# A change to a kernel

A Trainium2 kernel in raw Bass. Each change is traced through the code before it is run; then its result is given, and at the end why.

## The inputs

From the reference program:

~~~python
kernel_name = 'mk_gnn_ffn_d2_gnn_r8_1ed52c'
~~~

The reference program's inputs, by name, type and shape:

~~~text
x: float32 [6250, 256]
src: int32 [106250]
dst: int32 [106250]
edge_weight: float32 [106250]
L0_gnn_W6: float32 [256, 256]
L0_gnn_b6: float32 [256]
L0_gnn_W7: float32 [256, 256]
L0_gnn_b7: float32 [256]
L0_gnn_Wp: float32 [256, 256]
L0_gnn_bp: float32 [256]
L0_ffn_Wr: float32 [256, 8]
L0_ffn_br: float32 [8]
L0_ffn_W1: float32 [8, 256, 512]
L0_ffn_b1: float32 [8, 512]
L0_ffn_W2: float32 [8, 512, 256]
L0_ffn_b2: float32 [8, 256]
L0_ffn_gamma: float32 [256]
L0_ffn_beta: float32 [256]
L1_gnn_W1: float32 [256, 256]
L1_gnn_b1: float32 [256]
L1_gnn_W2: float32 [256, 256]
L1_gnn_b2: float32 [256]
L1_ffn_gate_w: float32 [256, 8]
L1_ffn_gate_b: float32 [8]
L1_ffn_w1: float32 [8, 256, 1024]
L1_ffn_b1: float32 [8, 1024]
L1_ffn_w2: float32 [8, 1024, 256]
L1_ffn_b2: float32 [8, 256]
~~~

## The kernel

This version passes the check below. Parts that the changes do not touch are left out, as marked.

~~~python
import concourse.bass as bass
from concourse import mybir
from contextlib import ExitStack
N = 6250
D = 256
NE = 106250
P = 128
NT = -(-N // P)
NP = NT * P
LAST = N - (NT - 1) * P
U = 7
VR = 4
RL = 4 * U
GROUPS = ((0, 2), (2, 4), (4, 5), (5, 6), (6, 7))
NI = NT // U
KC = D // P
ROW1 = D + 4
Q = 4
RS_ = 8
# ... lines 20 to 23 left out
NC = -(-(-(-NE // P)) // 16) * 16
NGR = NC // Q
AHEAD = 4
# ... lines 27 to 34 left out
FIRST, LAP = 6, 12
assert FIRST + LAP * NI + 4 + U <= NBT
NG = -(-NE // (P * P)) * P // Q
BK = 4
# ... lines 39 to 51 left out
DONE = [max(0, ((g - 7) * 242) >> 10) for g in range(NGR)]
READY = [min([g for g in range(NGR) if DONE[g] > t], default=NGR) for t in range(NT)]
TAIL = min(t for t in range(NT) if READY[t] + AHEAD >= NGR)
EARLY = {READY[t] + AHEAD: t for t in range(TAIL)}
# ... lines 56 to 59 left out
    def __init__(self, sem, base=0):
        self.sem, self.base, self.k, self.i, self.per = sem, base, 0, None, 0
# ... lines 62 to 76 left out
def gnn_ffn(nc, x, src, dst, edge_weight, W6, b6, W7, b7, Wp, bp, Wr, br, W1a, b1a, W2a, b2a, gamma, beta,
            G1, g1, G2, g2, gate_w, gate_b, w1, b1, w2, b2, out):
    f32, i32, u32, i16, bf16 = (mybir.dt.float32, mybir.dt.int32, mybir.dt.uint32, mybir.dt.int16, mybir.dt.bfloat16)
    ALU, ACT, AX, ENG = mybir.AluOpType, mybir.ActivationFunctionType, mybir.AxisListType, mybir.EngineType
# ... lines 81 to 87 left out
    tab4 = nc.dram_tensor("tab4", [NP, D], f32).ap()
# ... lines 89 to 94 left out
    with ctx:
        def sb(name, shape, dt=f32):
            return ctx.enter_context(nc.sbuf_tensor(name, shape, dt))
        def sem(name):
            return ctx.enter_context(nc.semaphore(name))
        X = sb("X", [P, NT * D])
        ACC = sb("ACC", [P, (NT + 1) * D])
        WORK = sb("WORK", [P, 14912])
        SRC = sb("SRC", [P, EC], i32)
        DST = sb("DST", [P, EC])
        EW = sb("EW", [P, EC])
        NRM = sb("NRM", [P, EC])
        XIN = sb("XIN", [P, U * D])
        XT = sb("XT", [P, U * D])
        WA = sb("WA", [P, KC * D])
        WBC = sb("WBC", [P, 2 * KC * D])
        BA = sb("BA", [P, D])
# ... lines 112 to 116 left out
        ONE = sb("ONE", [P, P])
# ... lines 118 to 126 left out
        RS = sb("RS", [P, NT])
        SD = sb("SD", [P, NT])
        DINV = sb("DINV", [P, NT])
# ... lines 130 to 133 left out
        SSQ = sb("SSQ", [P, NT])
        NRV = sb("NRV", [P, NT])
# ... lines 136 to 138 left out
        DIX = sb("DIX", [P, Q])
        DRX = sb("DRX", [P, Q])
        PRD = sb("PRD", [P, 4 * Q])
        DRT = sb("DRT", [P, 4 * Q])
        DRI = sb("DRI", [P, 4 * Q])
# ... lines 144 to 149 left out
        ZERO = sb("ZERO", [P, 1])
# ... lines 151 to 163 left out
        PS = [PSA[:, b * 512:(b + 1) * 512] for b in range(8)]
# ... lines 165 to 206 left out
        TU = WORK[:, 2 * U * D:3 * U * D]
        H7T = [WORK[:, 5376 + k * KC * GT:5376 + (k + 1) * KC * GT] for k in range(2)]
        HID = [XIN, XT]
        RUN, RSM = [XIN[:, k * D:(k + 1) * D] for k in range(2)], XIN[:, 2 * D:2 * D + NT]
        RSL, NEG = XIN[:, 3 * D:3 * D + 1], XIN[:, 3 * D + 1:3 * D + 2]
        SFT = [WORK[:, 8960 + k * KC * GT:8960 + (k + 1) * KC * GT] for k in range(2)]
        FT = [WORK[:, 8960 + k * D:8960 + (k + 1) * D] for k in range(BK)]
# ... lines 214 to 219 stand in the diff
        XG = [WORK[:, RS_ * Q * ROW1 + k * D:RS_ * Q * ROW1 + (k + 1) * D] for k in range(2)]
        W1S = WORK[:, 0:2 * KC * F0]
        W2S = WORK[:, 2048:2048 + 2 * FC0 * D]
        XT0 = WORK[:, 4096:4096 + KC * GT]
        H0 = WORK[:, 5888:5888 + 2 * FC0 * GT]
        B2P = ACC[:, 0:2 * D]
# ... lines 226 to 251 left out
        s_x, s_e, s_w, s_par = sem("x_loaded"), sem("edges_loaded"), sem("weights_loaded"), sem("parameters_loaded")
# ... lines 253 to 263 left out
        s_dost, s_accz, s_zf = sem("degree_column_stored"), sem("sums_cleared"), sem("slots_cleared")
# ... lines 265 to 268 left out
        s_mm, s_od, s_stg = sem("product_ready"), sem("product_taken"), sem("tile_stored")
        s_st = [sem(f"stores_of_batch_{k}") for k in range(2)]
        s_put = sem("tile_staged")
        s_free, s_tick = sem("groups_summed"), sem("ticks")
        s_row = [sem(f"rows_gathered_{q}") for q in range(RS_)]
        s_rx = [sem(f"first_rows_gathered_{q}") for q in range(PX)]
        s_sel, s_mx = sem("selection_ready"), sem("selection_more")
        s_p, s_pe = sem("sums_ready"), sem("sums_more")
        s_vx, s_sums = sem("further_window_steps"), sem("layer_summed")
        s_ri, s_rr = sem("wide_group_indices"), sem("wide_group_rows")
        s_rp, s_rs = sem("wide_group_products"), sem("wide_group_roots")
        s_span = sem("windows_ready")
        s_prd, s_dr = sem("degree_products_ready"), sem("degree_roots_ready")
        s_nm, s_scl = sem("norms_ready"), sem("selection_scaled")
        s_u2, s_rd = sem("second_product"), sem("rows_redone")
# ... lines 284 to 297 stand in the diff
        s_b1 = sem("second_biases_loaded")
        s_nid = sem("numbers_ready")
# ... lines 300 to 308 left out
        s_dv = sem("vector_steps")
        dve = Count(s_dv)
        block = ctx.enter_context(nc.Block())
        TAB1, TAB2, TAB3, TAB4 = range(4)
# ... lines 313 to 326 left out
        def wait_rows(engine, layer, g):
            if in_x(layer, g):
                engine.wait_ge(s_rx[slot_of(layer, g)], 16 * Q * (g // ROUND + 1))
            else:
                engine.wait_ge(s_row[slot_of(layer, g)], 16 * Q * (turn_of(layer, g) // RS_ + 1))
# ... lines 332 to 337 left out
        def window_count(engine, g):
            return nc.values_load_multi_w_load_instructions(
                EXTRA[0:1, bass.ds(g, 1)], engines=(engine,), min_val=0, max_val=NP // W,
                skip_runtime_bounds_check_because="a count of windows of nodes")[1][0]
# ... lines 342 to 344 left out
        def sums(t):
            return ACC[:, t * D:(t + 1) * D]
        def turned(n):
            return 2 if n == 1 else BK
        def early_f(t):
# ... lines 350 to 359 stand in the diff
            return PS[t % BK][:, 0:D]
        def slot_6(t):
# ... lines 362 to 368 left out
        def counts_of(v, j):
            first, end = GROUPS[j]
# ... lines 371 to 381 left out
        def load_edges(engine, into, edges):
            nb, blk = NE // (P * P), P * P
            rr, tail = (NE - nb * blk) // P, NE % P
# ... lines 385 to 391 left out
        def _(sp):
# ... lines 393 to 401 left out
            def store_table(k, tab):
                for i in range(NI):
                    b = i % 2
                    for u in range(U):
                        t = U * i + u
                        sp.wait_ge(s_put, NT * k + t + 1)
                        sp.dma_start(tab[t * P:(t + 1) * P, 0:D], sums(t) if k >= TAB3 else stage(t)).then_inc(s_st[b], 16)
                    if i:
                        sp.wait_ge(s_st[1 - b], stores_before(k, 1 - b) + 16 * U * ((i - 1) // 2 + 1))
                        sp.sem_inc(s_stg, U)
                sp.wait_ge(s_st[0], stores_before(k, 0) + 16 * U * 4)
                sp.sem_inc(s_stg, U)
            def tile_landed(k, t):
                sp.wait_ge(s_st[t % 2], stores_before(k, t % 2) + 16 * (t // 2 + 1))
                sp.sem_inc(s_stg, 1)
            def store_tiles(k, tab):
                for t in range(NT):
                    if 2 <= t <= TAIL:
                        tile_landed(k, t - 2)
# ... lines 421 to 427 stand in the diff
                    sp.wait_ge(s_st[b], stores_before(k + 1, b))
                sp.sem_inc(s_stg, NT - TAIL)
            redone = sp.alloc_register("redone_rows")
            sp.reg_mov(redone, 1)
            def store_redone(tab):
                with sp.If(window_count(ENG.SP, NG + 1) > 0):
                    with sp.Fori(0, NT) as t:
                        sp.wait_ge(s_rd, sp.snap(redone))
                        sp.sem_inc(s_tick, 1)
                        sp.dma_start(tab[ts(t, P), 0:D], REDO_Y).then_inc(s_rs, 16)
                        sp.reg_add(redone, redone, 1)
                    sp.nop()
            sp.wait_ge(s_metad, 32)
            sp.dma_start(META.rearrange("p (r c) -> p r c", r=2),
                         meta_d.rearrange("(a r) c -> a r c", a=1).to_broadcast([P, 2, EC])).then_inc(s_metal, 16)
            sp.dma_start(WA[:, :].rearrange("p (k d) -> p k d", k=KC),
                         W6.rearrange("(k p) d -> p k d", p=P)).then_inc(s_w, 16)
            for sb_t, dr in ((BA, b6), (BC, bp), (GAM, gamma), (BET, beta)):
                sp.dma_start(sb_t[:, :], dr.rearrange("(a d) -> a d", a=1).to_broadcast([P, D])).then_inc(s_par, 16)
            sp.dma_start(GBS[:, :], gate_b.rearrange("(a d) -> a d", a=1).to_broadcast([P, E1])).then_inc(s_par, 16)
# ... lines 448 to 458 left out
            for k in range(CLEAR):
                sp.dma_start(slots_x[k * 16 * P:(k + 1) * 16 * P, :].rearrange("(t p) d -> p t d", p=P),
                             FILL[:, :].rearrange("p (a d) -> p a d", a=1).to_broadcast([P, 16, ROW1])).then_inc(s_zf, 16)
# ... lines 462 to 468 left out
            sp.dma_start(DIB[:, 0:NP], degrees_d[0:1, :].to_broadcast([P, NP])).then_inc(s_dibd, 16)
            with nc.allow_non_contiguous_dma(reason="6272 elements, once"):
                sp.dma_start(CNT[:, :], degrees_d[1:2, :].rearrange("a (t p) -> p (a t)", p=P)).then_inc(s_cld, 16)
            def load_rows_again():
                sp.wait_ge(s_free, 4 + 2 * ROUND)
# ... lines 474 to 477 left out
            sp.wait_ge(s_sums, 1)
            for sb_t, dr in ((WB, W7), (WC, Wp)):
                sp.dma_start(sb_t.rearrange("p (k d) -> p k d", k=KC),
                             dr.rearrange("(k p) d -> p k d", p=P)).then_inc(s_w, 16)
# ... lines 482 to 485 left out
            for k, e in enumerate(chosen):
                sp.dma_start(W1S[:, k * KC * F0:(k + 1) * KC * F0].rearrange("p (k f) -> p k f", k=KC),
                             W1a[bass.ds(e, 1), :, :].rearrange("e (k p) f -> p (e k) f", p=P)).then_inc(s_fw, 16)
                with nc.allow_non_contiguous_dma(reason="512 elements, once"):
                    sp.dma_start(B1S[:, k * FC0:(k + 1) * FC0],
                                 b1a[bass.ds(e, 1), :].rearrange("e (f p) -> p (e f)", p=P)).then_inc(s_fw, 16)
            for k, e in enumerate(chosen):
                sp.dma_start(W2S[:, k * FC0 * D:(k + 1) * FC0 * D].rearrange("p (k f) -> p k f", k=FC0),
                             W2a[bass.ds(e, 1), :, :].rearrange("e (k p) f -> p (e k) f", p=P)).then_inc(s_fl, 16)
# ... lines 495 to 505 stand in the diff
                             w1[e].rearrange("(k p) f -> p k f", p=P)).then_inc(s_lw[k], 16)
                sp.dma_start(W2L[:, k * FC1 * D:(k + 1) * FC1 * D].rearrange("p (k f) -> p k f", k=FC1),
                             w2[e].rearrange("(k p) f -> p k f", p=P)).then_inc(s_lw[k], 16)
                sp.dma_start(B2L[k][:, :], b2[e:e + 1, :].to_broadcast([P, D])).then_inc(s_lw[k], 16)
            for i in range(NI):
# ... lines 511 to 517 left out
            sp.wait_ge(s_tt, 4 * NT)
            load_expert(0)
            for k in range(RL // U):
                sp.wait_ge(s_sct[k], 16 * U * len(range(k, NI, RL // U)))
# ... lines 522 to 533 left out
        def _(po):
# ... lines 535 to 569 left out
            def hold(semaphore, value):
                po.wait_ge(semaphore, value)
                po.sem_inc(s_tick, 1)
            turn = po.alloc_register("wide_turn")
# ... lines 574 to 587 left out
            def table_stored(k):
                po.wait_ge(s_stg, NT * (k + 1))
            po.memset(EWO[:, :], 1.0).then_inc(s_ewo, 1)
            po.memset(DEGROW, 0.0).then_inc(s_accz, 1)
# ... lines 592 to 606 left out
            table_stored(TAB2)
            po.wait_ge(s_sums, 1)
            gather_edges(1, tab2, D)
            gather_wide(tab2, D)
            table_stored(TAB3)
# ... lines 612 to 617 stand in the diff
            gather_wide(tab4, D)
            po.wait_ge(s_zf, 16 * CLEAR)
# ... lines 620 to 630 left out
            po.wait_ge(s_by, 16 * NI)
            po.wait_ge(s_out, 16 * (NI + 1))
# ... lines 633 to 651 left out
        def _(pe):
# ... lines 653 to 701 left out
            pe.wait_ge(s_w, 16)
            more, turn = pe.alloc_register("more_windows"), pe.alloc_register("wide_rows")
# ... lines 704 to 720 left out
            def gate_node(n):
                if n < NT + KC:
                    pe.wait_ge(s_lc, n + 1)
                for c in range(KC):
                    last = pe.matmul(slot_g(n), XG[n % 2][:, c * P:(c + 1) * P] if n < NT + KC else ONE[:, :],
                                     GWS[:, c * EM:(c + 1) * EM], start=(c == 0), stop=(c == KC - 1))
                last.then_inc(s_gate, 1)
            def gate_step(g):
                n, turn = divmod(g, 3)
                if turn == 1 and n < NT + KC:
# ... lines 731 to 755 stand in the diff
                        last = pe.transpose(PS[0][:, c * P:(c + 1) * P], REDO[:, c * P:(c + 1) * P], IDN[:, :])
# ... lines 757 to 763 stand in the diff
                    wait_rows(pe, layer, g)
                    if layer == 0:
                        pe.wait_ge(s_scl, g + 1)
                    else:
                        pe.wait_ge(s_sel, NGR * (layer - 1) + g + 1)
# ... lines 769 to 784 stand in the diff
                            pe.wait_ge(s_rr, pe.snap(turn))
                            pe.nop()
                            pe.reg_add(turn, turn, 16 * Q)
                            with pe.Fori(0, extra):
                                pe.wait_ge(s_mx, pe.snap(more))
# ... lines 790 to 797 stand in the diff
                if t >= turned(n):
                    pe.wait_ge(s_ft, NT * n + t - turned(n) + 1)
# ... lines 800 to 818 stand in the diff
            pe.wait_ge(s_put, NT * (TAB2 + 1))
            sum_edges(1)
            def third_up(i):
                pe.wait_ge(s_ft, NT + U * (i + 1))
# ... lines 823 to 843 left out
            pe.wait_ge(s_w, 48)
# ... lines 845 to 905 left out
            pe.matmul(PS[7][:, 0:2], ONE[0:1, :], SM[0:1, 120:122], start=True, stop=True).then_inc(s_wabp, 1)
            pe.wait_ge(s_fw, 64)
            for i in range(NI):
                up_products(i)
                if not i:
# ... lines 911 to 920 stand in the diff
                if j:
                    pe.wait_ge(s_pos, j)
                pe.wait_ge(s_oh, j + 1)
                pe.matmul(gate_of(j)[:, 256:256 + b - a], TRI[:, :], counts_of(OH, j), start=True, stop=False)
                pe.matmul(gate_of(j)[:, 256:256 + b - a], ONE[:, :], counts_of(CUM, j), start=False, stop=True)\
# ... lines 926 to 929 left out
            for t in range(NT):
                if t + BK - 1 < NT:
                    turn_sums(t + BK - 1, 3)
                pe.wait_ge(s_ft, NT * 3 + t + 1)
# ... lines 934 to 990 left out
        def _(ac):
# ... lines 992 to 1004 left out
            def normalise_first(t):
                if t >= 2 * U and t % U == 0:
                    ac.wait_ge(s_stg, t - U)
                ac.activation(stage(t), X[:, t * D:(t + 1) * D], ACT.Identity, bias=NMR[:, t:t + 1],
                              scale=RS[:, t:t + 1]).then_inc(s_put, 1)
            ac.activation(SM[0:1, 126:127], EPSL[0:1, :], ACT.Sqrt)
            for b in range(NBT):
# ... lines 1012 to 1014 left out
                for j in range(HB - PB):
                    k, c = b % 2 * HB + j, HB * b + j
                    last = ac.activation(LOWW[:, k * LOW:(k + 1) * LOW], LO[:, k * LOW:(k + 1) * LOW], ACT.Copy,
                                         scale=EW[:, c:c + 1])
# ... lines 1019 to 1031 left out
            def roots(g):
                h = slice(Q * (g % 4), Q * (g % 4 + 1))
                ac.wait_ge(s_prd, g + 1)
                ac.activation(DRT[:, h], PRD[:, h], ACT.Sqrt, bias=EPSD[:, :]).then_inc(s_dr, 1)
            def scale_selection(g):
                ac.wait_ge(s_nm, g + 1)
                for j in range(Q):
                    part = SEL[g % NS][:, j * P:(j + 1) * P]
                    last = ac.activation(part, part, ACT.Copy, scale=NRM[:, Q * g + j:Q * g + j + 1])
                last.then_inc(s_scl, 1)
# ... lines 1042 to 1057 stand in the diff
                scale_selection(g)
            for g in range(NGR):
                if g + 3 < NGR:
                    roots(g + 3)
# ... lines 1062 to 1073 stand in the diff
            ac.reg_mov(turn, 1)
            with ac.If(window_count(ENG.Activation, NG) > 0):
                with ac.Fori(0, NGR) as g:
                    with ac.If(window_count(ENG.Activation, g) > 0):
                        ac.wait_ge(s_rp, ac.snap(turn))
                        ac.activation(DRT[:, 0:Q], PRD[:, 0:Q], ACT.Sqrt, bias=EPSD[:, :]).then_inc(s_rs, 1)
# ... lines 1080 to 1089 stand in the diff
            def copy_batch(i):
                if i >= 2:
                    ac.wait_ge(s_u3, 4 * (i - 1))
                for u in range(U):
                    copy_turned(by_block(SFT[i % 2])[:, :, u * P:(u + 1) * P], U * i + u, 1)
            for i in range(2):
                copy_batch(i)
            for n in range(4 * NI):
# ... lines 1098 to 1101 left out
                ac.activation(H7T[i % 2][:, fo * GT + hf * (GT // 2):fo * GT + (hf + 1) * (GT // 2)],
                              PS[n % 3][:, 0:GT // 2], ACT.Relu, bias=B7C[:, fo:fo + 1]).then_inc(s_h7, 1)
# ... lines 1104 to 1127 left out
            def deviation_of_tiles(n, u0, u1):
                ac.wait_ge(s_v7, n)
                ac.activation(NR7[:, u0:u1].rearrange("p (u a) -> p u a", a=1),
                              MV7[:, 2 * u0:2 * u1].rearrange("p (u c) -> p u c", c=2)[:, :, 1:2],
                              ACT.Sqrt, bias=EPSL[:, :]).then_inc(s_d7, 1)
# ... lines 1133 to 1135 left out
            for i in range(1, NI):
                copy_rows(i)
                deviation_of_tiles(i, 0, U)
                gelus(i)
                deviation_of_batch(i - 1, 2)
# ... lines 1141 to 1170 stand in the diff
                copy_turned(by_block(FT[t % BK]), t, 3)
            def square(t):
                ac.wait_ge(s_a6, t + 1)
                if t >= 2:
                    ac.wait_ge(s_vb, NI * 3 + t - 1)
                ac.activation(SQD[t % 2], X[:, t * D:(t + 1) * D], ACT.Square, bias=LG[:, t * EM + E1:(t + 1) * EM],
                              accum_out=SSQ[:, t:t + 1]).then_inc(s_vb, 1)
                if t % U == U - 1:
                    i = t // U
                    ac.wait_ge(s_vb, NI * 3 + t + 1)
                    ac.activation(SD[:, U * i:U * (i + 1)], SSQ[:, U * i:U * (i + 1)], ACT.Sqrt, bias=EPSL[:, :],
                                  scale=1.0 / D).then_inc(s_sb, 1)
            def normalise(t):
# ... lines 1184 to 1188 left out
                ac.activation(RING[t % RL][:, 0:D], X[:, t * D:(t + 1) * D], ACT.Identity, bias=NMR[:, t:t + 1],
                              scale=RS[:, t:t + 1]).then_inc(s_nrm, 1)
# ... lines 1191 to 1194 left out
            for n in range(NT + KC):
# ... lines 1196 to 1198 left out
                ac.activation(XG[n % 2], slot_n(n), ACT.Copy).then_inc(s_lc, 1)
            ac.wait_ge(s_gate, NT + KC + 1)
            ac.activation(LG, PS[6][:, 0:NT * EM], ACT.Copy).then_inc(s_lc, 1)
            for c in range(KC):
                ac.activation(WG[:, c * DG + D:(c + 1) * DG], slot_g(NT + c), ACT.Copy).then_inc(s_lc, 1)
# ... lines 1204 to 1241 left out
        def _(ve):
            def settle():
                ve.wait_ge(s_dv, dve.now())
            def hold(semaphore, value):
                ve.wait_ge(semaphore, value)
                ve.sem_inc(s_tick, 1)
            step = dve.tell
            def slot(v, u):
                return v[:, u * D:(u + 1) * D]
# ... lines 1251 to 1316 left out
            for b in range(NBT):
# ... lines 1318 to 1333 left out
                i, turn = divmod(b - FIRST - LAP - 2, LAP)
# ... lines 1335 to 1360 left out
            z, zd, zx, zr, zw = (register(name, value) for name, value in (
# ... lines 1362 to 1422 left out
            def chained(ins):
                ins.then_inc(s_vx, 1)
                ve.reg_add(zx, zx, 1)
# ... lines 1426 to 1432 stand in the diff
                    hold(s_pe, ve.snap(z))
                    ve.reg_add(z, z, 1)
                    chained(ve.tensor_copy(REDO_T, PS[0][:, 0:D]))
# ... lines 1436 to 1451 stand in the diff
                            base = a_node(first_node(g))
                            chained(ve.tensor_copy(IDX[:, :], edges(SRC, g)))
                            ve.sem_inc(s_ri, 1)
                            if not layer:
                                wide_norms(g, base, extra)
                            chained(ve.tensor_copy(DRX[:, :], edges(DST, g)))
# ... lines 1458 to 1462 left out
                            with ve.Fori(0, extra) as e:
# ... lines 1464 to 1467 left out
                                ve.sem_inc(s_mx, 1)
                                hold(s_pe, ve.snap(z))
                                ve.reg_add(z, z, 1)
                                ve.reg_add(zu, zu, D)
                                chained(add_half(0, True, a_tile(ve.snap(zl))))
                                chained(add_half(0, False, a_tile(ve.snap(zu))))
                                ve.reg_mov(zx_next, zl)
# ... lines 1475 to 1482 stand in the diff
                d = DIE[:, 0:Q]
                chained(select(SELD, edges(REL, g)))
                chained(degrees_of(DEGS, SELD, base))
                chained(sum_of(d, DEGS))
                chained(ve.tensor_copy(DRX[:, :], edges(REL, g)))
# ... lines 1488 to 1496 left out
                ve.sem_inc(s_rp, 1)
# ... lines 1498 to 1509 left out
            def weigh(g):
                ve.tensor_tensor(edges(NRM, g), quad(DRI, g), edges(EW, g), ALU.mult).then_inc(s_nm, 1)
            def sum_weighted():
# ... lines 1513 to 1530 left out
                for g in range(NGR):
# ... lines 1532 to 1554 left out
                    ve.sem_inc(s_free, 1)
# ... lines 1556 to 1559 left out
            def look_for_late_groups():
# ... lines 1561 to 1569 left out
                step(ve.tensor_reduce(LATE[:, 0:1], BOUND, AX.X, ALU.max))
                settle()
                step(ve.tensor_scalar(LATE[:, 0:1], LATE[:, 0:1], 0.0, None, ALU.is_gt))
                settle()
                step(ve.tensor_tensor(LATE[:, 0:1], LATE[:, 0:1], LATE[:, 1:2], ALU.max))
# ... lines 1575 to 1581 stand in the diff
                            c = Q * g + j
                            last = ve.tensor_scalar(SEL[g % NS][:, j * P:(j + 1) * P], PLACES, DST[:, c:c + 1],
                                                    NRM[:, c:c + 1], ALU.is_equal, ALU.mult)
                        last.then_inc(s_sel, 1)
                    else:
                        place(SEL[g % NS], edges(DST, g)).then_inc(s_sel, 1)
                number_places()
                for g in range(AHEAD):
                    load_spots(g)
# ... lines 1591 to 1598 stand in the diff
                        load_spots(g + AHEAD)
# ... lines 1600 to 1605 stand in the diff
                    SDG[:, b % 12 * HB * W:(b % 12 + 1) * HB * W].rearrange("p (j n) -> p j n", n=W),
                    PLACES[:, 0:W].rearrange("p (a n) -> p a n", a=1).to_broadcast([P, HB, W]),
                    by_edge(REL[:, HB * b:HB * (b + 1)]).to_broadcast([P, HB, W]), ALU.is_equal)
            def add_degrees(sums, first):
                nodes = DEGROW[:, bass.ds(first, W)]
                return ve.tensor_tensor(nodes, nodes, sums, ALU.add)
            def wide_degrees():
                with ve.If(window_count(ENG.DVE, NG) > 0):
                    with ve.Fori(0, NGR) as g:
                        extra = window_count(ENG.DVE, g)
                        with ve.If(extra > 0):
# ... lines 1617 to 1619 left out
                            with ve.Fori(0, extra) as e:
                                chained(ve.tensor_scalar(DRX[:, :], DRX[:, :], float(W), None, ALU.subtract))
                                chained(select(SDG[:, 0:Q * W], DRX[:, :]))
                                ve.sem_inc(s_dmx, 1)
# ... lines 1624 to 1628 left out
            ve.wait_ge(s_accz, 1)
            for b in range(RS_):
                degree_selection(b).then_inc(s_sd, 1)
            for g in range(NGR):
                k, n = divmod(g, RS_)
                load_window(g)
                if not n:
                    ve.wait_ge(s_dp, g + RS_)
# ... lines 1637 to 1686 left out
            def add_to_mean(t):
                scale = RSL if t == NT - 1 else RS[:, t:t + 1]
# ... lines 1689 to 1839 left out
            def stage_third(i):
                tk = slice(U * i, U * (i + 1))
                ve.wait_ge(s_sb, 2 * NI + i + 1)
# ... lines 1843 to 1846 left out
                for t in range(U * i, U * (i + 1)):
                    ve.tensor_scalar(sums(t), X[:, t * D:(t + 1) * D], MV[:, 2 * t:2 * t + 1], RSD[:, t:t + 1],
                                     ALU.subtract, ALU.mult).then_inc(s_put, 1)
# ... lines 1850 to 1857 left out
            stage_third(NI - 2)
            take(NI - 1, 0, BK)
            step(finish(NI - 1, NI, 0, BK))
# ... lines 1861 to 1867 stand in the diff
            settle()
            def begin_node(t):
# ... lines 1870 to 1908 stand in the diff
                step(ve.tensor_copy(NID, NIDI.bitcast(i32)))
                step(ve.tensor_copy(E8, E8I.bitcast(i32)))
# ... lines 1911 to 2084 left out
~~~

## The check

Each version is built for the chip and then run in the instruction-level simulator with its race detector on. The run must end, and the outputs must be finite and agree with the reference within bounds. A version can fail by a data race, a semaphore race, a deadlock, NaN or inf, wrong values, a read of memory that it has not written, or a refusal by the build. The simulator fills memory that was never written with NaN and refuses most reads of bytes that still belong to an earlier tile.

## Change 1, to the kernel above

~~~diff
--- before.py
+++ after.py
@@ -214,6 +214,9 @@
         FT0 = [XT[:, 2 * Q * P + k * D:2 * Q * P + (k + 1) * D] for k in range(2)]
         STAGED = [XIN[:, 3 * Q * P:3 * Q * P + D], BB[:, :], SEL[4][:, 0:D]]
         REDO, REDO_T, REDO_Y = FT0[0], FT0[1], STAGED[0]
+        SCALED = [WORK[:, 9984 + k * D:9984 + (k + 1) * D] for k in range(3)]
+        HIDDEN = [WORK[:, 10752 + k * D:10752 + (k + 1) * D] for k in range(3)]
+        SQUARES = WORK[:, 11520:11520 + D]
         BOUND = WORK[0:1, RS_ * Q * ROW1 + NPW:RS_ * Q * ROW1 + NPW + NGR]
         LATE = WORK[0:1, RS_ * Q * ROW1 + NPW + NGR:RS_ * Q * ROW1 + NPW + NGR + 2]
         assert RS_ * Q * ROW1 + NPW + NGR + 2 <= 14912
@@ -284,14 +287,14 @@
         s_u3, s_h7, s_d3, s_a3 = sem("third_up"), sem("third_hidden"), sem("third_product"), sem("third_added")
         s_xn, s_xb = sem("node_sums_begun"), sem("node_sums_biased")
         s_u5, s_a5, s_u6, s_a6 = sem("fifth_product"), sem("fifth_taken"), sem("sixth_product"), sem("sixth_added")
-        s_nrv = sem("length_scales_ready")
+        s_nrv, s_own = sem("length_scales_ready"), sem("own_rows_loaded")
         s_tt, s_ft = sem("sums_transposed"), sem("transposed_sums_copied")
         s_mean, s_rl, s_e1, s_x1 = sem("mean_ready"), sem("route_logits"), sem("exp_input"), sem("exp_done")
         s_ex, s_wab, s_wabp = sem("experts_chosen"), sem("expert_weights_row"), sem("expert_weights_spread")
         s_fw, s_fl, s_fws = sem("first_weights_loaded"), sem("further_weights_loaded"), sem("chosen_experts_scaled")
         s_up, s_hid = sem("up_product"), sem("hidden_ready")
         s_v7, s_d7 = sem("variances_of_7"), sem("deviations_of_7")
-        s_w2, s_sq, s_nr = sem("second_weights_loaded"), sem("squares_ready"), sem("lengths_ready")
+        s_sq, s_nr = sem("squares_ready"), sem("lengths_ready")
         s_gate, s_pos = sem("rows_times_gate"), sem("positions_read")
         s_n6 = sem("last_scales")
         s_nrm, s_lt, s_lc = sem("rows_normalised"), sem("old_rows_transposed"), sem("old_rows_copied")
@@ -350,10 +353,12 @@
             return PS[4 if t <= TAIL else t - TAIL - 1][:, 0:D]
         def early_p(t):
             return PS[5 if t <= TAIL else t - TAIL + 1][:, 0:D]
-        def staged(t):
-            return STAGED[t % 2 if t < TAIL + 2 else 2]
+        def staged(k, t):
+            return (SCALED if k == TAB4 else STAGED)[t % 2 if t < TAIL + 2 else 2]
+        def early_ft(layer, t):
+            return (FT if layer else FT0)[t % 2]
         def stores_before(k, b):
-            return 16 * sum(((NT + 1 - b) // 2 if j == TAB2 else U * (4, 3)[b]) for j in range(k))
+            return 16 * sum(((NT + 1 - b) // 2 if j in (TAB2, TAB4) else U * (4, 3)[b]) for j in range(k))
         def slot_f(t, n):
             return PS[8 - turned(n) + t % turned(n)][:, 0:D]
         def slot_p(t):
@@ -421,7 +426,7 @@
                     if t == TAIL:
                         tile_landed(k, t - 1)
                     sp.wait_ge(s_put, NT * k + t + 1)
-                    sp.dma_start(tab[t * P:(t + 1) * P, 0:D], staged(t)).then_inc(s_st[t % 2], 16)
+                    sp.dma_start(tab[t * P:(t + 1) * P, 0:D], staged(k, t)).then_inc(s_st[t % 2], 16)
                     if k == TAB2 and READY[t] <= 2 * ROUND < READY[min(t + 1, NT - 1)]:
                         load_rows_again()
                 for b in range(2):
@@ -495,11 +500,19 @@
                 sp.dma_start(B2P[:, k * D:(k + 1) * D], b2a[bass.ds(e, 1), :].to_broadcast([P, D])).then_inc(s_fl, 16)
             for sb_t, dr in ((WA[:, :], G1), (WG, G2)):
                 sp.dma_start(sb_t.rearrange("p (k d) -> p k d", k=KC)[:, :, 0:D],
-                             dr.rearrange("(k p) d -> p k d", p=P)).then_inc(s_w2, 16)
+                             dr.rearrange("(k p) d -> p k d", p=P)).then_inc(s_w, 16)
             for sb_t, dr in ((BA, g1), (BB, g2)):
-                sp.dma_start(sb_t[:, :], dr.rearrange("(a d) -> a d", a=1).to_broadcast([P, D])).then_inc(s_w2, 16)
+                sp.dma_start(sb_t[:, :], dr.rearrange("(a d) -> a d", a=1).to_broadcast([P, D])).then_inc(s_w, 16)
             store_table(TAB3, tab3)
-            store_table(TAB4, tab4)
+            store_tiles(TAB4, tab4)
+            store_redone(tab4)
+            sp.wait_ge(s_sums, 3)
+            for t in range(NT):
+                if t:
+                    sp.wait_ge(s_own, 16 * t)
+                if t >= BK:
+                    sp.wait_ge(s_free, 4 + 3 * NGR + t - BK + RS_ + 2)
+                sp.dma_start(FT[t % BK], tab4[t * P:(t + 1) * P, :]).then_inc(s_own, 16)
             def load_expert(e):
                 k = e % 2
                 sp.dma_start(W1L[:, k * KC * F1:(k + 1) * KC * F1].rearrange("p (k f) -> p k f", k=KC),
@@ -612,6 +625,7 @@
             gather_edges(2, tab3, D)
             gather_wide(tab3, D)
             table_stored(TAB4)
+            po.wait_ge(s_sums, 3)
             po.iota(NIDI.bitcast(i32), pattern=[[P, NT]], base=0, channel_multiplier=1).then_inc(s_nid, 1)
             po.iota(E8I.bitcast(i32), pattern=[[0, NT], [1, E1]], base=0, channel_multiplier=0).then_inc(s_nid, 1)
             gather_edges(3, tab4, D)
@@ -731,25 +745,29 @@
                     turn_node(n)
                 if turn == 2 and 2 <= n < NT + KC + 3:
                     gate_node(n - 2)
-            def early_turn(t):
-                pe.wait_ge(s_free, 4 + READY[t])
+            def early_turn(layer, t):
+                pe.wait_ge(s_free, 4 + NGR * layer + READY[t])
                 if 0 < t <= TAIL:
-                    pe.wait_ge(s_ft, t)
+                    pe.wait_ge(s_ft, NT * layer + t)
                 for c in range(KC):
                     last = pe.transpose(early_f(t)[:, c * P:(c + 1) * P], sums(t)[:, c * P:(c + 1) * P], IDN[:, :])
                 last.then_inc(s_tt, 1)
-            def second_product(into, turned_rows):
-                pe.matmul(into, ONE[0:1, :], BA[0:1, :], start=True, stop=False)
+            def tile_product(layer, into, turned_rows):
+                if not layer:
+                    pe.matmul(into, ONE[0:1, :], BA[0:1, :], start=True, stop=False)
                 for c in range(KC):
                     last = pe.matmul(into, turned_rows[:, c * P:(c + 1) * P], WA[:, c * D:(c + 1) * D],
-                                     start=False, stop=(c == KC - 1))
+                                     start=(layer > 0 and c == 0), stop=(c == KC - 1))
                 return last
-            def early_product(t):
-                pe.wait_ge(s_ft, t + 1)
+            def early_product(layer, t):
+                pe.wait_ge(s_ft, NT * layer + t + 1)
                 if 0 < t <= TAIL:
-                    pe.wait_ge(s_put, NT * TAB2 + t)
-                second_product(early_p(t), FT0[t % 2]).then_inc(s_u2, 1)
-            def redo_second():
+                    if layer:
+                        pe.wait_ge(s_a5, t)
+                    else:
+                        pe.wait_ge(s_put, NT * TAB2 + t)
+                tile_product(layer, early_p(t), early_ft(layer, t)).then_inc(s_u5 if layer else s_u2, 1)
+            def redo_products(layer):
                 with pe.Fori(0, NT):
                     pe.wait_ge(s_mx, pe.snap(more))
                     for c in range(KC):
@@ -757,7 +775,7 @@
                     last.then_inc(s_pe, 1)
                     pe.reg_add(more, more, 1)
                     pe.wait_ge(s_mx, pe.snap(more))
-                    second_product(PS[1][:, 0:D], REDO_T).then_inc(s_pe, 1)
+                    tile_product(layer, PS[1][:, 0:D], REDO_T).then_inc(s_pe, 1)
                     pe.reg_add(more, more, 1)
             def sum_edges(layer):
                 for g in range(NGR):
@@ -769,16 +787,16 @@
                     product(SEL[g % NS], rows_of(layer, g), g % 4).then_inc(s_p, 1)
                     if layer == 3:
                         gate_step(g)
-                    if layer == 0 and g in EARLY:
-                        early_turn(EARLY[g])
-                    if layer == 0 and g - 1 in EARLY:
-                        early_product(EARLY[g - 1])
-                if layer == 0:
+                    if layer in (0, 2) and g in EARLY:
+                        early_turn(layer, EARLY[g])
+                    if layer in (0, 2) and g - 1 in EARLY:
+                        early_product(layer, EARLY[g - 1])
+                if layer in (0, 2):
                     for t in range(TAIL, NT):
-                        early_turn(t)
+                        early_turn(layer, t)
                     for t in range(TAIL, NT):
-                        early_product(t)
-                with pe.If(window_count(ENG.PE, NG + (layer == 0)) > 0):
+                        early_product(layer, t)
+                with pe.If(window_count(ENG.PE, NG + (layer in (0, 2))) > 0):
                     with pe.Fori(0, NGR) as g:
                         extra = window_count(ENG.PE, g)
                         with pe.If(extra > 0):
@@ -790,8 +808,8 @@
                                 product(SELX, ROWS[0:Q], 0).then_inc(s_pe, 1)
                                 pe.reg_add(more, more, 1)
                         pe.nop()
-                    if layer == 0:
-                        redo_second()
+                    if layer in (0, 2):
+                        redo_products(layer)
                     pe.nop()
                 pe.wait_ge(s_sums, layer + 1)
             def turn_sums(t, n):
@@ -800,19 +818,6 @@
                 for c in range(KC):
                     last = pe.transpose(slot_f(t, n)[:, c * P:(c + 1) * P], sums(t)[:, c * P:(c + 1) * P], IDN[:, :])
                 last.then_inc(s_tt, 1)
-            def tile_products(w, used, taken, n):
-                for t in range(BK - 1):
-                    turn_sums(t, n)
-                for t in range(NT):
-                    if t + BK - 1 < NT:
-                        turn_sums(t + BK - 1, n)
-                    pe.wait_ge(s_ft, NT * n + t + 1)
-                    if t >= BK:
-                        pe.wait_ge(taken, t - BK + 1)
-                    for c in range(KC):
-                        last = pe.matmul(slot_p(t), FT[t % BK][:, c * P:(c + 1) * P], w[:, c * D:(c + 1) * D],
-                                         start=(c == 0), stop=(c == KC - 1))
-                    last.then_inc(used, 1)
             pe.wait_ge(s_span, 1)
             pe.wait_ge(s_par, 144)
             sum_edges(0)
@@ -911,10 +916,9 @@
                     pe.wait_ge(s_fws, 1)
                 down_products(i)
             pe.wait_ge(s_od, NT)
+            pe.wait_ge(s_w, 112)
             sum_edges(2)
-            pe.wait_ge(s_w2, 64)
-            tile_products(WA, s_u5, s_a5, 2)
-            pe.wait_ge(s_a5, NT)
+            pe.wait_ge(s_put, NT * (TAB4 + 1))
             sum_edges(3)
             def positions(j):
                 a, b = 0, E1 * (U * (GROUPS[j][1] - GROUPS[j][0]) + 1)
@@ -1042,16 +1046,16 @@
             def copy_turned(into, t, n):
                 ac.wait_ge(s_tt, NT * n + t + 1)
                 ac.activation(into, by_block(slot_f(t, n)), ACT.Copy).then_inc(s_ft, 1)
-            def copy_early(t):
-                ac.wait_ge(s_tt, t + 1)
+            def copy_early(layer, t):
+                ac.wait_ge(s_tt, NT * layer + t + 1)
                 if t >= 2:
-                    ac.wait_ge(s_u2, t - 1)
-                ac.activation(FT0[t % 2], early_f(t), ACT.Copy).then_inc(s_ft, 1)
+                    ac.wait_ge(s_u5 if layer else s_u2, t - 1)
+                ac.activation(early_ft(layer, t), early_f(t), ACT.Copy).then_inc(s_ft, 1)
             def rectify(t):
                 ac.wait_ge(s_u2, t + 1)
                 if 2 <= t < TAIL + 2:
                     ac.wait_ge(s_stg, NT * TAB2 + t - 1)
-                ac.activation(staged(t), early_p(t), ACT.Relu).then_inc(s_put, 1)
+                ac.activation(staged(TAB2, t), early_p(t), ACT.Relu).then_inc(s_put, 1)
             for g in range(3):
                 roots(g)
             for g in range(2):
@@ -1062,12 +1066,12 @@
                 if g + 2 < NGR:
                     scale_selection(g + 2)
                 if g in EARLY:
-                    copy_early(EARLY[g])
+                    copy_early(0, EARLY[g])
                 if g - 2 in EARLY:
                     rectify(EARLY[g - 2])
             rectify(TAIL - 1)
             for t in range(TAIL, NT):
-                copy_early(t)
+                copy_early(0, t)
             for t in range(TAIL, NT):
                 rectify(t)
             turn = ac.alloc_register("wide_turn")
@@ -1080,10 +1084,12 @@
                         ac.reg_add(turn, turn, 1)
                     ac.nop()
                 ac.nop()
+            def clear_sums():
+                for first, end in ((0, U), (U, NT + 1)):
+                    ac.activation(ACC[:, first * D:end * D], ZERO[:, :].to_broadcast([P, (end - first) * D]), ACT.Copy)\
+                        .then_inc(s_accz, 1)
             ac.wait_ge(s_sums, 1)
-            for first, end in ((0, U), (U, NT + 1)):
-                ac.activation(ACC[:, first * D:end * D], ZERO[:, :].to_broadcast([P, (end - first) * D]), ACT.Copy)\
-                    .then_inc(s_accz, 1)
+            clear_sums()
             ac.wait_ge(s_cnt, 1)
             ac.activation(DINV[:, :], CNT[:, :], ACT.Sqrt).then_inc(s_root, 1)
             ac.wait_ge(s_par, 144)
@@ -1141,30 +1147,47 @@
             deviation_of_tiles(NI, 0, BK)
             deviation_of_tiles(NI + 1, BK, U)
             deviation_of_batch(NI - 1, 2)
-            for t in range(NT):
+            def shift_node(t):
                 ac.wait_ge(s_xn, t + 1)
                 x_t = X[:, t * D:(t + 1) * D]
                 ac.activation(x_t, x_t, ACT.Identity, bias=NMR[:, t:t + 1]).then_inc(s_xb, 1)
-            def square(t):
-                i, u = divmod(t, U)
+            def length(t):
                 ac.wait_ge(s_a5, t + 1)
-                ac.activation(TU[:, u * D:(u + 1) * D], HID[i % 2][:, u * D:(u + 1) * D], ACT.Square,
-                              accum_out=SSQ[:, t:t + 1]).then_inc(s_sq, 1)
-                if u == U - 1:
-                    ac.wait_ge(s_sq, t + 1)
-                    ac.activation(NRV[:, U * i:U * (i + 1)], SSQ[:, U * i:U * (i + 1)], ACT.Sqrt).then_inc(s_nr, 1)
+                ac.activation(SQUARES, HIDDEN[t % 3], ACT.Square, accum_out=SSQ[:, t:t + 1]).then_inc(s_sq, 1)
+                ac.wait_ge(s_sq, t + 1)
+                ac.activation(NRV[:, t:t + 1], SSQ[:, t:t + 1], ACT.Sqrt).then_inc(s_nr, 1)
             def stage_scaled(t):
-                i, u = divmod(t, U)
-                if not u:
-                    ac.wait_ge(s_nrv, i + 1)
-                ac.activation(sums(t), HID[i % 2][:, u * D:(u + 1) * D], ACT.Copy, scale=NRV[:, t:t + 1])\
-                    .then_inc(s_put, 1)
-            for t in range(NT):
-                square(t)
-                if t >= U + 2:
-                    stage_scaled(t - U - 2)
-            for t in range(NT - U - 2, NT):
+                ac.wait_ge(s_nrv, t + 1)
+                if 2 <= t < TAIL + 2:
+                    ac.wait_ge(s_stg, NT * TAB4 + t - 1)
+                ac.activation(staged(TAB4, t), HIDDEN[t % 3], ACT.Copy, scale=NRV[:, t:t + 1]).then_inc(s_put, 1)
+            for g in range(NGR):
+                if g < NT:
+                    shift_node(g)
+                if g in EARLY:
+                    copy_early(2, EARLY[g])
+                if g - 2 in EARLY:
+                    length(EARLY[g - 2])
+                if g - 3 in EARLY:
+                    stage_scaled(EARLY[g - 3])
+            copy_early(2, TAIL)
+            length(TAIL - 1)
+            for t in range(TAIL + 1, NT):
+                copy_early(2, t)
+            stage_scaled(TAIL - 1)
+            length(TAIL)
+            for t in range(TAIL, NT):
+                if t + 1 < NT:
+                    length(t + 1)
                 stage_scaled(t)
+            with ac.If(window_count(ENG.Activation, NG + 1) > 0):
+                with ac.Fori(0, NT):
+                    ac.wait_ge(s_rp, ac.snap(turn))
+                    ac.activation(DRT[:, 0:1], PRD[:, 0:1], ACT.Sqrt).then_inc(s_rs, 1)
+                    ac.reg_add(turn, turn, 1)
+                ac.nop()
+            ac.wait_ge(s_sums, 3)
+            clear_sums()
             def copy_last(t):
                 if t >= BK:
                     ac.wait_ge(s_u6, t - BK + 1)
@@ -1426,7 +1449,7 @@
                 hold(s_vx, ve.snap(zx))
             def window_of(g):
                 return firsts[g // RS_][g % RS_]
-            def redo_second():
+            def redo_products(layer):
                 with ve.Fori(0, NT) as t:
                     chained(ve.tensor_copy(REDO, ACC[:, ts(t, D)]))
                     ve.sem_inc(s_mx, 1)
@@ -1436,16 +1459,31 @@
                     ve.sem_inc(s_mx, 1)
                     hold(s_pe, ve.snap(z))
                     ve.reg_add(z, z, 1)
-                    chained(ve.tensor_scalar(REDO_Y, PS[1][:, 0:D], 0.0, None, ALU.max))
+                    if layer:
+                        redo_lengths(t)
+                    else:
+                        chained(ve.tensor_scalar(REDO_Y, PS[1][:, 0:D], 0.0, None, ALU.max))
                     ve.sem_inc(s_rd, 1)
                     ve.reg_add(zr, zr, 15)
                     hold(s_rs, ve.snap(zr))
                     ve.reg_add(zr, zr, 1)
+            def redo_lengths(t):
+                chained(ve.tensor_copy(DIX[:, 0:1], DINV[:, bass.ds(t, 1)]))
+                chained(ve.scalar_tensor_tensor(REDO_Y, PS[1][:, 0:D], DIX[:, 0:1], BA[:, :], ALU.mult, ALU.add))
+                chained(ve.tensor_tensor(REDO_T, REDO_Y, REDO_Y, ALU.mult))
+                chained(ve.tensor_reduce(PRD[:, 0:1], REDO_T, AX.X, ALU.add))
+                ve.sem_inc(s_rp, 1)
+                hold(s_rs, ve.snap(zr))
+                ve.reg_add(zr, zr, 1)
+                chained(ve.tensor_scalar(DRI[:, 0:1], DRT[:, 0:1], 1e-12, None, ALU.max))
+                chained(ve.reciprocal(DRI[:, 0:1], DRI[:, 0:1]))
+                chained(ve.tensor_tensor(DRI[:, 0:1], DRI[:, 0:1], DIX[:, 0:1], ALU.mult))
+                chained(ve.tensor_scalar(REDO_Y, REDO_Y, DRI[:, 0:1], None, ALU.mult))
             def wide_groups(layer):
-                with ve.If(window_count(ENG.DVE, NG + (layer == 0)) > 0):
-                    if layer == 0:
-                        ve.wait_ge(s_put, NT * (TAB2 + 1))
-                        ve.wait_ge(s_stg, NT * (TAB2 + 1))
+                with ve.If(window_count(ENG.DVE, NG + (layer in (0, 2))) > 0):
+                    if layer in (0, 2):
+                        ve.wait_ge(s_put, NT * (TAB4 + 1 if layer else TAB2 + 1))
+                        ve.wait_ge(s_stg, NT * (TAB4 + 1 if layer else TAB2 + 1))
                     with ve.Fori(0, NGR) as g:
                         extra = window_count(ENG.DVE, g)
                         with ve.If(extra > 0):
@@ -1475,8 +1513,8 @@
                                 ve.reg_mov(zl, zu)
                                 ve.reg_mov(zu, zx_next)
                         ve.nop()
-                    if layer == 0:
-                        redo_second()
+                    if layer in (0, 2):
+                        redo_products(layer)
                     ve.nop()
                 ve.sem_inc(s_sums, 1)
             def wide_norms(g, base, extra):
@@ -1575,7 +1613,7 @@
                 settle()
                 step(ve.tensor_copy(EXTRA[:, NG + 1:NG + 2], LATE[:, 0:1]))
                 settle()
-            def sum_edges(layer, between):
+            def sum_edges(layer, between, tail=None):
                 def choose(g):
                     if layer == 1:
                         for j in range(Q):
@@ -1591,8 +1629,8 @@
                     choose(g)
                 for g in range(NGR):
                     spot = spots_of(g)
-                    if layer == 1 and not g:
-                        ve.wait_ge(s_accz, 3)
+                    if layer != 2 and not g:
+                        ve.wait_ge(s_accz, 3 if layer == 1 else 5)
                     ve.wait_ge(s_p, NGR * layer + g + 1)
                     add_sums(g % 4, spot).then_inc(s_free, 1)
                     if g + AHEAD < NGR:
@@ -1600,6 +1638,8 @@
                         choose(g + AHEAD)
                     between(g)
                     ve.wait_ge(s_free, 4 + NGR * layer + g + 1)
+                if tail:
+                    tail()
                 wide_groups(layer)
             def degree_selection(b):
                 return ve.tensor_tensor(
@@ -1861,7 +1901,7 @@
             take(NI - 1, BK, U)
             finish(NI - 1, NI + 1, BK, U).then_inc(s_vb, 1)
             stage_third(NI - 1)
-            ve.wait_ge(s_w2, 64)
+            ve.wait_ge(s_w, 112)
             step(ve.tensor_scalar(OPR[:, :], RS[:, :], 1.0, None, ALU.add))
             step(ve.scalar_tensor_tensor(NMR[:, :].rearrange("p (t a) -> p t a", a=1), means, -1.0,
                                          RS[:, :].rearrange("p (t a) -> p t a", a=1), ALU.mult, ALU.mult))
@@ -1870,39 +1910,40 @@
                 if t < NT:
                     x_t = X[:, t * D:(t + 1) * D]
                     ve.scalar_tensor_tensor(x_t, x_t, OPR[:, t:t + 1], BB[:, :], ALU.mult, ALU.add).then_inc(s_xn, 1)
+            def hidden(t):
+                ve.wait_ge(s_u5, t + 1)
+                if t >= 3:
+                    ve.wait_ge(s_put, NT * TAB4 + t - 2)
+                ve.scalar_tensor_tensor(HIDDEN[t % 3], early_p(t), DINV[:, t:t + 1], BA[:, :],
+                                        ALU.mult, ALU.add).then_inc(s_a5, 1)
+            def length_scale(t):
+                ve.wait_ge(s_nr, t + 1)
+                nr = NRV[:, t:t + 1]
+                step(ve.tensor_scalar(nr, nr, 1e-12, None, ALU.max))
+                settle()
+                step(ve.reciprocal(nr, nr))
+                settle()
+                ve.tensor_tensor(nr, nr, DINV[:, t:t + 1], ALU.mult).then_inc(s_nrv, 1)
+            def node_and_lengths(g):
+                begin_node(g)
+                if g - 2 in EARLY:
+                    hidden(EARLY[g - 2])
+                if g - 3 in EARLY:
+                    length_scale(EARLY[g - 3])
+            def last_lengths():
+                for t in range(TAIL - 1, NT):
+                    hidden(t)
+                    if t >= TAIL:
+                        length_scale(t - 1)
+                length_scale(NT - 1)
             ve.wait_ge(s_put, NT * (TAB3 + 1))
-            sum_edges(2, begin_node)
-            def copy_turned(t):
-                ve.wait_ge(s_tt, 2 * NT + t + 1)
-                if t >= BK:
-                    ve.wait_ge(s_u5, t - BK + 1)
-                ve.tensor_copy(FT[t % BK], slot_f(t, 2)).then_inc(s_ft, 1)
-            def hidden(t):
-                i, u = t // U, t % U
-                if i >= 2:
-                    ve.wait_ge(s_put, NT * TAB4 + t - 2 * U + 1)
-                ve.wait_ge(s_u5, t + 1)
-                ve.scalar_tensor_tensor(slot(HID[i % 2], u), slot_p(t), DINV[:, t:t + 1], BA[:, :],
-                                        ALU.mult, ALU.add).then_inc(s_a5, 1)
-            def length_scales(i):
-                ve.wait_ge(s_nr, i + 1)
-                nr = NRV[:, U * i:U * (i + 1)]
-                step(ve.tensor_scalar(nr, nr, 1e-12, None, ALU.max))
-                settle()
-                step(ve.reciprocal(nr, nr))
-                settle()
-                ve.tensor_tensor(nr, nr, DINV[:, U * i:U * (i + 1)], ALU.mult).then_inc(s_nrv, 1)
-            for m in range(NT + BK - 1):
-                if m < NT:
-                    copy_turned(m)
-                t = m - BK + 1
-                if t >= 0:
-                    hidden(t)
-                    if t % U == 1 and t > U:
-                        length_scales(t // U - 1)
-            length_scales(NI - 1)
-            ve.wait_ge(s_put, NT * (TAB4 + 1))
+            sum_edges(2, node_and_lengths, last_lengths)
             def prepare_gating(g):
+                if RS_ <= g < RS_ + NT:
+                    t = g - RS_
+                    ve.wait_ge(s_own, 16 * (t + 1))
+                    step(ve.tensor_tensor(sums(t), sums(t), FT[t % BK], ALU.add))
+                    settle()
                 if g != RS_:
                     return
                 ve.wait_ge(s_nid, 2)
~~~

### Trace

1. The diff in order.
 - New WORK views: `SCALED` 9984..10752, `HIDDEN` 10752..11520, `SQUARES` 11520..11776.
 - Semaphores: `s_own` is added and `s_w2` is dropped. The G1, G2, g1 and g2 loads now count on `s_w`, up to 112.
 - `staged`, `early_ft` and `stores_before` take the layer or TAB4 into account.
 - SP: `store_tiles(TAB4)`, `store_redone(tab4)`, then own rows of `tab4` into `FT[t % 4]`.
 - Pool: waits `s_sums` 3 before `iota`.
 - PE: early turns and products also run in layer 2 (banks 4 and 5, tail banks 0 to 3), and `tile_products` is gone.
 - ACT: early copies, lengths and scaled staging run inside layer 2, with a second `clear_sums`.
 - DVE: `hidden` and `length_scale` run inside layer 2, a `tail`, `redo_lengths`, an `s_accz` 5 wait, and own rows added to `sums(t)` in layer 3.

2. Constants. NT=49, NGR=208. `DONE[g]` is (g-7)*242>>10, so READY[0]=12, READY[45]=202, READY[46]=206, READY[47]=READY[48]=208. TAIL=46. EARLY maps 16→0, …, 202→44, 206→45, with keys 4 or 5 apart.

3. WORK overlap. `ROWS` ends at 8*4*260=8320 and `FT` is 8960..9984. The new views follow without overlap and end at 11776, below 14912. `H0` and `SFT` covered this range earlier. Their PE readers come before the layer 2 products in PE order, and ACT and DVE write the new views only after `s_tt` or `s_u5` from those products. This closes for the printed views. The places of `NIDI` and `E8I` are left out.

4. Store counts. For TAB4, `(NT+1-b)//2` gives 25 and 24 tiles, matching t%2 over 49 tiles. `s_stg` gains 46 single steps (tiles 0..45) plus NT-TAIL=3, which is 49. `stage_scaled(2)` waits 147+1, tile 0 landed. `stage_scaled(47)` waits 147+46, tile 45 landed, and both use slot 1. Tile 48 takes unused slot 2. Counts agree.

5. Can the middle of layer 2 deadlock? Take t=0.
 - PE turns at g=16 after `s_free` 4+416+12. ACT copies after `shift_node(16)`, which needs DVE `begin_node(16)`, which needs only product 16.
 - PE issues `early_product` at 17. DVE `hidden(0)` runs at 18 and ACT `length(0)` at its 18. DVE `length_scale(0)` at 19 follows `begin_node(19)`, so ACT can pass `shift_node(19)` and stage.
 No cycle.

6. Can the tail deadlock?
 - DVE order: hidden 45, hidden 46, scale 45, hidden 47, scale 46, hidden 48, scale 47, scale 48.
 - ACT order: copy 46, length 45, copies 47 and 48, stage 45, length 46, length 47, stage 46, length 48, stage 47, stage 48.
 - Copy 48 needs product 46, which needs hidden 45 and copy 46. `hidden(48)` needs stage 45, which needs scale 45, which needs length 45.
 All are met.

7. PSUM. Bank 4 is reused after `s_ft` and bank 5 after `s_a5` t. Turns 47 and 48 use banks 0 and 1 after `s_free` 4+416+208, when all sums have been taken. Products 47 and 48 use banks 2 and 3. Before layer 3, PE waits `s_put` 49*4, which follows every `hidden` and every copy. The Trainium skill's PSUM page requires guarding by bank × quadrant, and these waits do so.

8. `HIDDEN[t % 3]` is rewritten after `s_put` 147+t-2, which is stage t-3. `length(t-3)` finished before that by `wait_ge(s_sq, t + 1)`. The three `NRV` steps are separated by `settle()`. Closed.

9. Does `if layer != 2 and not g: wait s_accz 5` stop layer 0? `sum_weighted` has its own `for g in range(NGR)` with `s_free`, and `choose` produces `s_sel`, which PE waits on only for layers 1 and up. So layer 0 does not appear to pass here. In layer 3 the count is 1+2+2=5, issued by ACT after `s_sums` 3. It closes.

10. `s_w`: PE waits 48 before the routing that selects the experts, and SP issues the four G loads after DMAs indexed by `chosen`, so these increments cannot meet the 48. The waits for 112 cover all four. The redo paths depend on flag NG+1; the `zr` arithmetic is +1 for the root, then +16 for the store, which agrees with `s_rs`.

11. Own rows. SP waits `s_own` 16*t, so DMAs are serial on the semaphore. For t=4 it waits `s_free` 628+10, meaning groups 0..9 are added. The reader of `FT[0]` is in `between(8)`, which settles before `add_sums(9)`. Reuse of FT is ordered. DVE at g=8+t waits for DMA t, which needs only groups up to t+5, so there is no deadlock.

12. Is `step(ve.tensor_tensor(sums(t), sums(t), FT[t % BK], ALU.add))` ordered against the edge sums in ACC? The DVE order in layer 3 is
 `add_sums(g % 4, spot).then_inc(s_free, 1)`, `load_spots`, `choose(g + AHEAD)`, `between(g)`, and only then `ve.wait_ge(s_free, 4 + NGR * layer + g + 1)`.
 The wait for the completion of `add_sums(g)` stands after `between(g)`. Inside `between`, the only wait before the new add is `s_own`. In layer 3, `choose` calls `place(...)`, which increments `s_sel`; no printed line there waits for `s_free`.

13. Do the two ever touch the same tile? The new add has t=g-8. Groups hold 512 edges in node order (the slope of `DONE`, 242/1024, is close to 49/208), and there are 17 edges per node on average.
 - g=8: t=0, window starts near node 241, tile 1. Disjoint.
 - g=9: t=1, first node near 271, tile 2. Disjoint.
 - g=10: t=2, edges from 5120, first node near 301, tile 2 (nodes 256..383). Same tile.
 - g=11: t=3, first node near 331, and a 128-place window reaches tile 3. Likely the same tile.
 - A middle trip, g=30: t=22, window near tile 7. Disjoint, as is g=56: t=48 against tile 13.
 So at g=10 `add_sums` writes ACC tile 2 and the new add reads and rewrites that tile with no wait on `s_free` 4+624+11.

14. Could another wait supply that order? `s_own` 48 comes from DMA t=2, which waits only for `s_own` 32 and, once, `s_sums` 3. The preceding `settle()` in `between(9)` ran before `add_sums(10)` was issued. Neither covers it. Queue order does not suffice: the Trainium skill's VectorE page says that the DRAIN between Vector instructions does not make a same-engine read-after-write safe and that a semaphore is needed. It also measured that one intervening operation removes the stale read, and `place` does intervene here, so values could come out right. Yet this is timing, not an ordering edge, and the kernel's `settle()` between dependent Vector steps follows the semaphore rule.

15. Weighing. Counts, banks and slots in layer 2 close. The remaining fault is the read and write of `sums(2)` at g=10 of layer 3 while `add_sums(10)` is ordered by nothing. It lies on every schedule, since both are in one fixed stream with no covering wait between. The forecast is that the race detector reports a data race on ACC. The residual doubt is whether the detector accepts same-engine order, and what the left-out `place` and `add_sums` contain.

Verdict before the run: it fails with a data race (chance of passing: 27 in 100).

### Result

The version failed with a data race.

~~~text
RaceCondition: Single-core race (core 0)
READ(ACC) without proper synchronization with prior op WRITE(ACC) which is DVE instruction #5501, but this READ is only synchronized with DVE instructions through #5499.
Prior Instruction I-51513 : DVE TensorTensor out=[dt.float32@ACC_set:R[DVE_tmp_51516][[12800, 64], [1, 256]]] in=[dt.float32@ACC_set:R[DVE_tmp_51516][[12800, 64], [1, 256]], dt.float32@PSA_set+1024:[[4096, 64], [1, 256]]] op=AluOpType.add  update:S[groups_summed]++1
Current Instruction I-51520 : DVE TensorTensor wait:S[own_rows_loaded]>=48 out=[dt.float32@ACC_set+512:[[12800, 128], [1, 256]]] in=[dt.float32@ACC_set+512:[[12800, 128], [1, 256]], dt.float32@WORK_set+9472:[[14912, 128], [1, 256]]] op=AluOpType.add  update:S[vector_steps]++1
~~~

## Trying a fix

Steps 12 to 14 found it: `s_own` 48 and ACC offset 512 give t=2, g=10. `add_sums(10)` is the write, #5501; only DVE through #5499 is covered. The own-row add must wait for `s_free` 4+624+11. Waiting there spares the other `between` bodies.

~~~diff
--- before.py
+++ after.py
@@ -1943,4 +1943,5 @@
                     t = g - RS_
                     ve.wait_ge(s_own, 16 * (t + 1))
+                    ve.wait_ge(s_free, 4 + NGR * 3 + g + 1)
                     step(ve.tensor_tensor(sums(t), sums(t), FT[t % BK], ALU.add))
                     settle()
~~~

`add_sums(g)` raises `s_free` to exactly the awaited count before `between(g)`, so the wait can be met and orders the own-row add after it. The existing `settle()` orders the next group's sum after the add. No count or space changes, and every own-row trip is covered. The risk is a second fault that this stop hid, in the rest of layer 3 or in left-out lines that reuse WORK or ACC. Chance of passing: 82 in 100.

The patched version passed the check.

The run confirms the order that the added wait supplies, and no second fault showed; the patched version was not run on a chip. The patch cures the fault. It gives up only the overlap of the own-row add with the window add of the same trip. The wait could also be moved ahead of `between(g)` in `sum_edges`, which would hold back the callback of every layer that `sum_edges` serves.

## Why change 1 failed

The rule comes from the check's message and from the Trainium skill's VectorE page: queue order does not make a same-engine read after write on VectorE safe, so the reader needs a wait that covers the writer or an explicit drain between the two.

Before the change no printed callback touched these sums (the one of layer 1 is left out), and the wait after `between(g)` kept one window add apart from the next.

Harm on a chip is unclear: that page also measured that one intervening Vector op removes the stale read, and `place(...)` intervenes here.

The trace in hindsight. Steps 12 to 14 decided it and hold: they named the pair of adds and the trip that the message shows. The recounts of READY, TAIL, `s_accz` 5 and `s_w` 112 hold too. The failing run settles the doubt in step 15: the detector does not accept same-engine order for these two Vector instructions. Steps 12, 14 and 15 rested partly on the left-out `add_sums`, `place` and `load_spots`, step 9 on the left-out part of `sum_weighted`, and step 13 on edges coming in node order. The patched version passes with the layer 2 tail and the own-row loads of steps 4 to 11 unchanged.

To carry over. When a Vector instruction that touches a shared accumulator is put into a callback, check whether the callback runs before the wait for the completion of the accumulator's last write, and work out at which trip the two address ranges meet.
